# A change to a kernel

A Trainium2 kernel in raw Bass. Each change is traced through the code before it is run; then its result is given, and at the end why.

## The inputs

From the reference program:

~~~python
kernel_name = 'mk_flamingo_gated_d2_seqx_r4_8cc0fa'
~~~

The reference program's inputs, by name, type and shape:

~~~text
x: float32 [16, 256, 256]
ctx_1024: float32 [16, 256, 256]
mask_1xSxS2_ik0: int32 [1, 256, 256]
g_xattn: float32 [2]
g_ffn: float32 [2]
L0_xattn_Wq: float32 [256, 256]
L0_xattn_Wkv: float32 [256, 512]
L0_xattn_Wout: float32 [256, 256]
L0_ffn_W1: float32 [1024, 256]
L0_ffn_b1: float32 [1024]
L0_ffn_W2: float32 [256, 1024]
L0_ffn_b2: float32 [256]
L1_xattn_Wq: float32 [256, 256]
L1_xattn_bq: float32 [256]
L1_xattn_Wk: float32 [256, 256]
L1_xattn_bk: float32 [256]
L1_xattn_Wv: float32 [256, 256]
L1_xattn_bv: float32 [256]
L1_xattn_Wo: float32 [256, 256]
L1_xattn_bo: float32 [256]
L1_ffn_w_router: float32 [8, 256]
L1_ffn_w_up: float32 [8, 1024, 256]
L1_ffn_b_up: float32 [8, 1024]
L1_ffn_w_down: float32 [8, 256, 1024]
L1_ffn_b_down: float32 [8, 256]
~~~

## The kernel

This version passes the check below. Parts that the changes do not touch are left out, as marked.

~~~python
import concourse.bass as bass
from concourse import mybir
F32, F16, BF16 = mybir.dt.float32, mybir.dt.float16, mybir.dt.bfloat16
I32, U32 = mybir.dt.int32, mybir.dt.uint32
ALU, ACT = mybir.AluOpType, mybir.ActivationFunctionType
X = mybir.AxisListType.X
P = 128
NB, T, D = 16, 256, 256
NH, DH = 16, 16
FF = 1024
NE = 8
TT, DT, FT = T // P, D // P, FF // P
SLOT = 32
EPS = 1e-5
MASKED = -1.0e30
TILE = 256
NTOK = NB * T
TILES = (2 * NTOK + NE * (TILE - 1)) // TILE
REGION = NTOK + TILE
PIECE = 1024
# ... lines 21 to 27 left out
    def __init__(self, first, trip=None):
        self.first, self.trip = first, trip
        self.par = first % 2
# ... lines 31 to 45 left out
class Unit:
    def __init__(self, layer, batch):
        self.layer, self.batch = layer, batch
        self.first = unit_number(layer, batch.first)
    def count(self, per, off):
        n = per * self.first + off
        return n if self.batch.trip is None else self.batch.trip * (per * 2 * PER_TRIP) + n
SLOTS = {
    "prep": {"ln": 1, "ctx": 1, "norm": 2, "prep_z": 5, "prep_k": 7, "prep_q": 9, "prep_v": 10, "stack0": 12},
    "mid_a": {"evac1": 1, "late": 0, "mid_o0": 3, "mid_o1": 4, "ctx_load": 5, "mid_oT": 6, "mid_out": 8,
# ... lines 56 to 58 left out
              "piece1": 12, "stack1": 14, "send1": 15},
    "post": {"evac1": 1, "post_o0": 3, "post_o1": 4, "post_oT": 6, "post_out": 8, "post_normz": 9,
             "post_z": 11, "rows": 11, "post_logit": 13},
    "share": {"weights": 6},
# ... lines 63 to 75 stand in the diff
                dense=[(stage, b) for stage, b in dense.items() if 0 <= b < NB])
def half_slots(half):
    out = []
    if half["maxima"]:
        out.append((SHIFT_AT[0], "shift0", "shift", half["maxima"]))
    if half["sums"]:
        out.append((SHIFT_AT[1], "shift1", "shift", half["sums"]))
        out.append((EVAC_AT, "evac0", "evac", half["sums"]))
    for stage, b in half["dense"]:
        out += [(at, name, stage, b) for name, at in SLOTS[stage].items()]
# ... lines 86 to 93 stand in the diff
        plan.append((i, half((0, i), first_maxima, rank=i - 4, mid_b=i - 1, post=i - 3)))
        plan.append((i, half((1, i - 2), (0, i + 1) if i + 1 < NB else (1, NB - 2),
                             prep=i + 2, mid_a=i, share=i - 3)))
    plan.append((NB, half((1, NB - 2), None, rank=NB - 4, mid_b=NB - 1, post=NB - 3)))
    plan.append((NB, half(None, (1, NB - 1), post=NB - 2, rank_late=NB - 3)))
    plan.append((NB + 1, half((1, NB - 1), None, rank_late=NB - 2, experts=0)))
    plan.append((NB + 2, half(post=NB - 1)))
    plan.append((NB + 2, half(rank_late=NB - 1)))
    for (_, before), (_, after) in zip(plan, plan[1:]):
        after["tail"] = before["sums"]
    return plan
# ... lines 105 to 107 left out
    for _, half in PLAN:
        for _, name, stage, b in half_slots(half):
# ... lines 110 to 116 left out
class Use:
    def __init__(self, name, key, trip):
        n = USE[name, key]
        self.bank = n % SPARE
        self.n = n // SPARE
        self.trip = trip
    def count(self, back=0):
        n = self.n + 1 - back
        return n if self.trip is None else self.trip * (USES_PER_TRIP // SPARE) + n
def rr(ap, pattern, **kw):
    return ap.rearrange(pattern, **kw)
def build(nc, a, out):
# ... lines 129 to 135 left out
    keep = lambda name, shape, dt: nc.alloc_sbuf_tensor(name, shape, dt)[:]
    ident = keep("ident", [P, P], F32)
    ident_b = keep("ident_b", [P, P], BF16)
    before = keep("before", [P, P], BF16)
    ones_b = keep("ones_b", [P, P], BF16)
    ones_f = keep("ones_f", [P, P], F32)
# ... lines 142 to 148 left out
    class Carver:
        def __init__(self, at=0):
            self.at = at
        def __call__(self, shape, dt):
            n = 1
            for d in shape[1:]:
                n *= d
            words = n if dt in (F32, I32, U32) else n // 2
            assert self.at + words <= ARENA, (self.at, words)
            v = arena[0:shape[0], self.at:self.at + words]
            self.at += words
            v = v if dt == F32 else v.bitcast(dt)
            letters = "abcdef"[:len(shape) - 1]
            if len(letters) > 1:
                v = v.rearrange(f"p ({' '.join(letters)}) -> p {' '.join(letters)}",
                                **{c: d for c, d in zip(letters[1:], shape[2:])})
            return v
    sb = Carver()
    stacks = [[[sb([P, NH, T], F16) for p in range(2)] for w in range(2)] for l in range(2)]
    q_st, k_st = ([stacks[l][w] for l in range(2)] for w in range(2))
# ... lines 169 to 172 left out
    wqkv = [sb([P, 2, 3, DT, D], F16) for l in range(2)]
    wo = [sb([P, 2, DT, D], F16) for l in range(2)]
    w1 = sb([P, DT, FF], F16)
    w2 = sb([P, FT, D], F16)
    wr = sb([P, 2, DT, NE], F16)
# ... lines 178 to 181 left out
    mask = sb([P, 2, TT, T], BF16)
    x_in = sb([P, TT, D], F32)
    x_res = sb([P, TT, D], F32)
# ... lines 185 to 188 left out
    stats = {k: sb([P, TT, 6], F32) for k in ("prep", "mid", "post")}
    mv = {k: sb([P, TT, 2], F32) for k in ("prep", "mid", "post")}
    ve = {k: sb([P, TT], F32) for k in ("prep", "mid", "post")}
    rstd = {k: sb([P, TT], F32) for k in ("prep", "mid", "post")}
    z = {k: sb([P, TT, D], F32) for k in ("prep", "mid", "post")}
    zT = {k: sb([P, 2, DT, T], F16) for k in ("prep", "mid", "post")}
    ctx_f = sb([P, DT, T], F32)
# ... lines 196 to 203 left out
    rden = [sb([P, NH], F32) for tt in range(TT)]
# ... lines 205 to 223 left out
    piece_f = sb([P, PIECE], F32)
    piece_h = sb([P, 2, PIECE], F16)
    psum = nc.alloc_psum_tensor("psum", [P, 8, 512], F32)[:]
# ... lines 227 to 229 left out
    spare = [psum[:, 8 - SPARE + k, :] for k in range(SPARE)]
    S = {}
    def s(name):
        if name not in S:
            S[name] = sem(name)
        return S[name]
# ... lines 236 to 241 left out
        use = Use(name, b.first, b.trip)
        return s(f"spare_read{use.bank}"), use.count()
    class Links:
        def __init__(self, eng, name, per, batch):
            self.eng, self.name, self.per, self.batch, self.k = eng, name, per, batch, 0
        def link(self, ins, alone=False):
            self.k += 1
            ins.then_inc(s(self.name), 1)
            self.eng.wait_ge(s(self.name), self.batch.lin(self.per, self.k))
            if alone:
                apart(self.eng, self.batch.lin(self.per, self.k))
# ... lines 253 to 260 left out
        for head in range(NH):
# ... lines 262 to 281 left out
        for step, half in PLAN:
# ... lines 283 to 288 left out
        for step, half in PLAN:
# ... lines 290 to 299 left out
    class Tensor(Idle):
        def __init__(self, pe):
            self.pe = pe
        def claim(self, use):
            if due(use.count(1)):
                self.pe.wait_ge(s(f"spare_read{use.bank}"), use.count(1))
            return spare[use.bank]
        def filled(self, ins, use):
            ins.then_inc(s(f"spare_full{use.bank}"), 1)
        def maximum(self, u, head):
            pe, l, b = self.pe, u.layer, u.batch
            if head == 0:
                pe.wait_ge(s(f"stack_in{l}{b.par}"), b.pair(128, 128))
            if due(u.count(NH, head - 1)):
                pe.wait_ge(s("smax_done"), u.count(NH, head - 1))
            bank = s_ps[head % 2]
            q, k = q_st[l][b.par], k_st[l][b.par]
            for tt in range(TT):
                if l:
                    nc.tensor.matmul(bank[:, tt * T:(tt + 1) * T], ident_b, mask[:, 0, tt, :], start=True, stop=False)
                last = nc.tensor.matmul(bank[:, tt * T:(tt + 1) * T], q[0:64, head, tt * P:(tt + 1) * P],
                                        k[0:64, head, :], start=not l, stop=True)
            last.then_inc(s("scores_ready"), 1)
        def sum(self, u, head):
# ... lines 324 to 329 stand in the diff
            q, k = q_st[l][b.par], k_st[l][b.par]
# ... lines 331 to 338 stand in the diff
        def tail(self, u, head):
            self.weigh(u, head)
        def weigh(self, u, head):
            pe = self.pe
            slot, group = head % 4, head // 4
            if head % 8 == 0:
                if due(u.count(1, 0)):
                    pe.wait_ge(s(f"sums_read{head // 8}"), u.count(1, 0))
            pe.wait_ge(s("probs_ready"), u.count(NH, head + 1))
            dst = pv_ps[slot * SLOT:(slot + 1) * SLOT, group // 2, (group % 2) * T:(group % 2 + 1) * T]
            va = v_aug[u.layer][u.batch.par]
            for kt in range(TT):
# ... lines 351 to 353 left out
        def shift(self, u, g, use):
            bank = self.claim(use)
            self.pe.wait_ge(s("smax_done"), u.count(NH, 8 * g + 8))
# ... lines 357 to 367 left out
        def project(self, use, w, act):
            bank = self.claim(use)
            for m in range(DT):
                terms = [(i, j, dt) for i, j in ((0, 0), (0, 1), (1, 0)) for dt in range(DT)]
                for n, (i, j, dt) in enumerate(terms):
                    last = nc.tensor.matmul(bank[:, m * T:(m + 1) * T], w[:, i, dt, m * P:(m + 1) * P],
                                            act[:, j, dt, :], start=n == 0, stop=n == len(terms) - 1)
            self.filled(last, use)
        def project_rows(self, use, w, act):
            bank = self.claim(use)
            for tt in range(TT):
                terms = [(i, j, dt) for i, j in ((0, 0), (0, 1), (1, 0)) for dt in range(DT)]
                for n, (i, j, dt) in enumerate(terms):
                    last = nc.tensor.matmul(bank[:, tt * D:(tt + 1) * D], act[:, i, dt, tt * P:(tt + 1) * P],
                                            w[:, j, dt, :], start=n == 0, stop=n == len(terms) - 1)
            self.filled(last, use)
        def dense(self, kind, what, b, use):
# ... lines 385 to 391 stand in the diff
                l = 0 if kind == "prep" else 1
                if what == "q":
                    act = zT[kind]
                    pe.wait_ge(*read_use("prep_z" if kind == "prep" else "mid_z1", b))
                else:
                    act = ctx[b.par] if l == 0 else ctx_late
                    pe.wait_ge(*((s("ctx_ready"), b.lin(1, 1)) if l == 0 else (s("ctx_late_in"), b.lin(16, 16))))
                w = wqkv[l][:, :, "qkv".index(what)]
                (self.project_rows if what == "v" else self.project)(use, w, act)
            elif what in ("o0", "o1"):
                for k in range(2):
                    pe.wait_ge(s(f"sums_read{k}"), Unit(int(kind == "post"), b).count(1, 1))
                tt = int(what[1])
                bank = self.claim(use)
                for g in range(4):
                    last = nc.tensor.transpose(bank[:, g * P:(g + 1) * P], sums[:, g, tt * P:(tt + 1) * P], ident)
                self.filled(last, use)
            elif what == "oT":
                pe.wait_ge(*read_use(kind + "_o0", b))
                pe.wait_ge(*read_use(kind + "_o1", b))
                self.transposes(use, att)
            elif what == "out":
                pe.wait_ge(*read_use(kind + "_oT", b))
# ... lines 415 to 420 stand in the diff
                    ft = 2 * c + m
                    for n in range(2 * DT):
                        last = nc.tensor.matmul(bank[:, m * T:(m + 1) * T], w1[:, n % DT, ft * P:(ft + 1) * P],
                                                zT["mid"][:, n // DT, n % DT, :], start=n == 0, stop=n == 2 * DT - 1)
                self.filled(last, use)
            elif what in ("down0", "down1"):
# ... lines 427 to 429 left out
                bank = self.claim(use)
                for n in range(2 * FT):
                    last = nc.tensor.matmul(bank[:, 0:D], h[:, n // FT, n % FT, tt * P:(tt + 1) * P],
                                            w2[:, n % FT, :], start=n == 0, stop=n == 2 * FT - 1)
                self.filled(last, use)
            elif what == "logit":
                pe.wait_ge(*read_use("post_z", b))
# ... lines 437 to 452 left out
    class Scalar(Idle):
        def __init__(self, act):
            self.act = act
        def sum(self, u, head):
            if due(u.count(NH, head - 3)):
                self.act.wait_ge(s("weighed"), u.count(NH, head - 3))
            self.act.wait_ge(s("scoresT_ready"), u.count(NH, head + 1))
            nc.scalar.activation(rr(probs[head % 4], "p a b -> p (a b)"), st_ps[head % 2], ACT.Exp,
                                 scale=DH ** -0.5).then_inc(s("probs_ready"), 1)
        def keep_context(self, b):
            self.act.wait_ge(s("ctx_ready"), b.lin(1, 1))
            self.act.dma_start(ctx_late, ctx[b.par]).then_inc(s("ctx_late_in"), 16)
        def evac(self, u, k):
            self.act.wait_ge(s("weighed"), u.count(NH, 8 * k + 8))
            nc.scalar.activation(rr(sums[:, 2 * k:2 * k + 2], "p a b -> p (a b)"), pv_ps[:, k, :], ACT.Copy
                                 ).then_inc(s(f"sums_read{k}"), 1)
        def full(self, use):
            self.act.wait_ge(s(f"spare_full{use.bank}"), use.count())
            return spare[use.bank]
        def dense(self, kind, what, b, use):
# ... lines 473 to 494 left out
            elif what == "v":
                l = int(kind == "mid")
                bank = self.full(use)
                nc.scalar.activation(v_aug[l][b.par][:, :, :, 0:DH],
                                     bank.rearrange("p (t h d) -> p t h d", t=TT, h=NH), ACT.Copy).then_inc(read, 1)
# ... lines 500 to 516 left out
    def nc_hi(act, src, dst, bias, name):
        if bias is None:
            nc.scalar.activation(rr(dst, "p a b -> p (a b)"), src, ACT.Copy).then_inc(s(name), 1)
# ... lines 520 to 524 left out
    class Vector(Idle):
# ... lines 526 to 528 left out
        def maximum(self, u, head):
            self.dve.wait_ge(s("scores_ready"), u.count(NH, head + 1))
            nc.vector.reduce_max(smax[u.layer][:, :, head:head + 1],
                                 s_ps[head % 2].rearrange("p (t k) -> p t k", t=TT), X).then_inc(s("smax_done"), 1)
        def full(self, use):
            self.dve.wait_ge(s(f"spare_full{use.bank}"), use.count())
            return spare[use.bank]
        def shift(self, u, g, use):
            bank = self.full(use)
            if due(u.count(16, 0)):
                self.dve.wait_ge(s(f"shift_in{g}"), u.count(16, 0))
            nc.vector.tensor_copy(shift[g], bank[0:8, 0:T]).then_inc(s(f"spare_read{use.bank}"), 1)
        def lo(self, b, use, hi_name, src_bias, hi, lo, ready):
# ... lines 542 to 551 left out
            last.then_inc(s(f"spare_read{use.bank}"), 1)
        def moments(self, links, kind, x, name):
# ... lines 554 to 558 left out
            nc.vector.tensor_scalar(ve[kind].unsqueeze(2), m[:, :, 1:2], EPS, None, ALU.add
                                    ).then_inc(s("var_" + name), 1)
        def norm(self, kind, x, name, b):
            self.dve.wait_ge(s("rstd_" + name), b.lin(1, 1))
            for tt in range(TT):
                last = nc.vector.tensor_scalar(z[kind][:, tt, :], x[:, tt, :], mv[kind][:, tt, 0:1],
                                               rstd[kind][:, tt:tt + 1], ALU.subtract, ALU.mult)
# ... lines 566 to 572 stand in the diff
                links.done()
            elif what == "norm":
                self.norm(kind, x_in, "prepz", b)
            elif what == "normz" and kind == "mid":
# ... lines 577 to 590 left out
            elif what in ("o0", "o1"):
# ... lines 592 to 596 left out
                nc.vector.tensor_tensor(att[:, tt, :].rearrange("p (h c) -> p h c", c=DH), bank[:, :, 0:DH],
                                        rden[tt].unsqueeze(2).broadcast_to([P, NH, DH]), ALU.mult
                                        ).then_inc(s(f"spare_read{use.bank}"), 1)
# ... lines 600 to 602 left out
            elif what == "out" and kind == "mid":
                bank = self.full(use)
                dve.wait_ge(s("x_res_in"), b.lin(16, 16))
                nc.vector.scalar_tensor_tensor(rr(x1, "p a b -> p (a b)"), bank, gates[:, 0:1],
                                               rr(x_res, "p a b -> p (a b)"), ALU.mult, ALU.add
                                               ).then_inc(s(f"spare_read{use.bank}"), 1)
                dve.wait_ge(s(f"spare_read{use.bank}"), use.count())
# ... lines 610 to 612 left out
            elif what.startswith("up"):
                c = int(what[2])
                dve.wait_ge(s(f"spare_read{use.bank}"), use.count())
                nc.vector.tensor_tensor(h[:, 1, 2 * c:2 * c + 2, :], h_f[c % 2], h[:, 0, 2 * c:2 * c + 2, :],
                                        ALU.subtract).then_inc(s("h_lo_ready"), 1)
            elif what in ("down0", "down1"):
# ... lines 619 to 623 left out
                nc.vector.scalar_tensor_tensor(x2[:, tt, :], bank[:, 0:D], gates[:, 2:3], x1[:, tt, :],
                                               ALU.mult, ALU.add).then_inc(s(f"spare_read{use.bank}"), 1)
# ... lines 626 to 631 left out
            elif what == "out" and kind == "post":
# ... lines 633 to 636 left out
                nc.vector.scalar_tensor_tensor(rr(x3, "p a b -> p (a b)"), bank, gates[:, 1:2],
                                               rr(x2b[b.par], "p a b -> p (a b)"), ALU.mult, ALU.add
                                               ).then_inc(s(f"spare_read{use.bank}"), 1)
                dve.wait_ge(s(f"spare_read{use.bank}"), use.count())
# ... lines 641 to 644 left out
            elif what == "logit":
# ... lines 646 to 653 left out
                last.then_inc(s(f"spare_read{use.bank}"), 1)
                nc.vector.tensor_tensor(gap.unsqueeze(2), top[:, :, 1:2], top[:, :, 0:1],
                                        ALU.subtract).then_inc(s("gap_ready"), 1)
                dve.wait_ge(s(f"spare_read{use.bank}"), use.count())
# ... lines 658 to 666 left out
            elif what == "weights":
                dve.wait_ge(s("ratio_ready"), b.lin(1, 1))
                if due(b.pair(64, 0)):
                    dve.wait_ge(s(f"scattered{b.par}"), b.pair(64, 0))
# ... lines 671 to 683 left out
            elif what == "rank":
# ... lines 685 to 689 left out
                nc.vector.tensor_tensor(new, bank[:, 2 * NE:3 * NE], old, ALU.add).then_inc(s(f"spare_read{use.bank}"), 1)
                dve.wait_ge(s(f"spare_read{use.bank}"), use.count())
# ... lines 692 to 701 left out
    class Pool(Idle):
# ... lines 703 to 708 left out
        def dense(self, kind, what, b, use):
            pool = self.pool
            if what == "ctx":
# ... lines 712 to 714 left out
                pool.wait_ge(s("ctx_in"), b.lin(16, 16))
                apart(pool, b.lin(16, 16))
                c = ctx[b.par]
                nc.gpsimd.tensor_copy(c[:, 0], ctx_f).then_inc(s("ctx_hi"), 1)
                pool.wait_ge(s("ctx_hi"), b.lin(1, 1))
                apart(pool, b.lin(1, 1))
                nc.gpsimd.tensor_tensor(c[:, 1], ctx_f, c[:, 0], ALU.subtract).then_inc(s("ctx_ready"), 1)
# ... lines 722 to 725 left out
            elif what == "normz" and kind == "mid":
                pool.wait_ge(s("z_ready_midz"), b.lin(1, 1))
                apart(pool, b.lin(1, 1))
                nc.gpsimd.tensor_tensor(x1, x1, b2, ALU.add).then_inc(s("x1b_ready"), 1)
# ... lines 730 to 733 left out
            elif what == "rows":
                pool.wait_ge(s("z_ready_postz"), b.lin(1, 1))
                apart(pool, b.lin(1, 1))
                if due(b.pair(64, 0)):
                    pool.wait_ge(s(f"scattered{b.par}"), b.pair(64, 0))
                apart(pool, b.pair(64, 0))
                nc.gpsimd.tensor_copy(rows[b.par][0][:, :, 0:D], z[kind])
                nc.gpsimd.tensor_copy(rows[b.par][1][:, :, 0:D], z[kind]).then_inc(s("rows_copied"), 1)
            elif what == "x2b":
# ... lines 743 to 747 left out
                nc.gpsimd.tensor_tensor(x2b[b.par], x2, bo, ALU.add).then_inc(s("x2b_ready"), 1)
            elif what in ("piece0", "piece1"):
                k = int(what[-1])
                if due(b.lin(32, 16 * (k + 1))):
                    pool.wait_ge(s("piece_in"), b.lin(32, 16 * (k + 1)))
# ... lines 753 to 756 left out
                nc.gpsimd.tensor_copy(piece_h[:, 0, :], piece_f).then_inc(s("piece_hi"), 1)
# ... lines 758 to 761 left out
            elif what == "rank":
# ... lines 763 to 766 left out
                for tt in range(TT):
                    for k in range(2):
# ... lines 769 to 771 left out
                        ).then_inc(s(f"scattered{b.par}"), 16)
    def load_expert(sp, e):
        for which in range(2):
            sp.dma_start(rr(w_exp[:, e, which], "p i w -> p (i w)"), split_dram[e, which].rearrange("p i k w -> p i (k w)")
                         ).then_inc(s(f"expert_in{e}"), 16)
    class Sync(Idle):
        def __init__(self, sp):
            self.sp = sp
        def shift(self, u, g, use):
            self.sp.wait_ge(s(f"spare_read{use.bank}"), use.count())
# ... lines 782 to 784 left out
        def stage(self, l, b, use):
            sp = self.sp
            sp.wait_ge(s(f"spare_read{use.bank}"), use.count())
            apart(sp, use.count())
            sp.dma_start(qk_dram[l][b.par].rearrange("w i (m p) t -> p (w i m) t", p=P),
                         rr(qk[l], "p w i m t -> p (w i m) t")).then_inc(s(f"qk_out{l}"), 16)
# ... lines 791 to 799 left out
        def load_ctx(self, b):
            self.sp.wait_ge(s("ctx_ready"), b.lin(1, 1))
            apart(self.sp, b.lin(1, 1))
            if b.trip is not None or b.first + 1 < NB:
                self.sp.dma_start(ctx_f, a["ctxT"][b.lin(1, 1)].rearrange("(c p) t -> p c t", p=P)
                                  ).then_inc(s("ctx_in"), 16)
        def piece(self, b, k):
# ... lines 807 to 810 left out
            if k == 0:
                src = (a["w_up"], a["w_down"])[which][b.pair(1)][:, PIECE:]
            elif b.trip is None and b.first == NB - 1:
                return
            else:
                src = (a["w_down"], a["w_up"])[which][b.pair(1, which)][:, :PIECE]
            sp.dma_start(piece_f, src).then_inc(s("piece_in"), 16)
        def dense(self, kind, what, b, use):
            sp = self.sp
            if what == "ctx" and b.trip is None and b.first < 2:
                self.load_ctx(b)
            elif what == "load" and (b.trip is not None or b.first + 2 < NB):
                self.load_ctx(b.back(-2))
            elif kind == "prep" and what == "q":
                self.stage(0, b, use)
            elif what == "stack0":
                self.stack(0, b)
            elif kind == "mid" and what == "q":
# ... lines 829 to 834 stand in the diff
                if b.trip is not None or b.first + 1 < NB:
                    sp.dma_start(x_res, a["x"][b.lin(1, 1)].rearrange("(c p) d -> p c d", p=P)
                                 ).then_inc(s("x_res_in"), 16)
            elif what == "norm":
                sp.wait_ge(s("z_ready_prepz"), b.lin(1, 1))
                apart(sp, b.lin(1, 1))
                if b.trip is not None or b.first + 1 < NB:
                    sp.dma_start(x_in, a["x"][b.lin(1, 1)].rearrange("(c p) d -> p c d", p=P)
                                 ).then_inc(s("x_in"), 16)
# ... lines 844 to 848 left out
            elif what in ("send0", "send1"):
                self.piece(b, int(what[-1]))
            elif kind == "post" and what == "out":
                sp.wait_ge(s("var_postz"), b.lin(1, 1))
# ... lines 853 to 887 stand in the diff
                     (ld_rows[0][:, 1, :], a["b2"].partition_broadcast(P)),
                     (ld_rows[1][:, 0, :], a["bo"].partition_broadcast(P)),
# ... lines 890 to 913 stand in the diff
            nc.gpsimd.memset(half_f, -0.5)
            nc.gpsimd.iota(experts_f, [[1, NE]], base=0, channel_multiplier=0, allow_small_or_imprecise_dtypes=True)
            nc.gpsimd.iota(taken[0], [[REGION, NE]], base=0, channel_multiplier=0, allow_small_or_imprecise_dtypes=True)
            nc.gpsimd.iota(tile_n, [[1, TILES]], base=0, channel_multiplier=0, allow_small_or_imprecise_dtypes=True)
            nc.gpsimd.iota(target, [[P, TT]], base=0, channel_multiplier=1, allow_small_or_imprecise_dtypes=True)
            pool.wait_ge(s("fill"), 2)
            nc.gpsimd.affine_select(out=ident, in_=ident, pattern=[[-1, P]], compare_op=ALU.not_equal, fill=1.0,
                                    base=0, channel_multiplier=1).then_inc(s("fill"), 1)
            nc.gpsimd.affine_select(out=before, in_=before, pattern=[[1, P]], compare_op=ALU.is_gt, fill=0.0,
                                    base=0, channel_multiplier=-1).then_inc(s("fill"), 1)
            pool.wait_ge(s("fill"), 4)
            nc.gpsimd.tensor_copy(ident_b, ident)
            for p in range(2):
                for l in range(2):
                    nc.gpsimd.memset(v_aug[l][p], 1.0)
                for k in range(2):
# ... lines 930 to 972 stand in the diff
    ends = [keep(f"ends{k}", [1, NE], F32) for k in range(2)]
    passed = keep("passed", [1, TILES, NE], F32)
    passed_n = keep("passed_n", [1, TILES, NE], F32)
    expert_f = keep("expert_f", [1, TILES], F32)
    start_f = keep("start_f", [1, TILES], F32)
    base_f = keep("base_f", [1, TILES], F32)
    expert_i = keep("expert_i", [1, TILES], I32)
    base_i = keep("base_i", [1, TILES], I32)
    pad_i = keep("pad_i", [1, NE], I32)
    last_taken = taken[NB % 2]
    def make_tables(dve):
        steps = [0]
        def link(ins):
            steps[0] += 1
            ins.then_inc(s("table_dve"), 1)
            dve.wait_ge(s("table_dve"), steps[0])
# ... lines 989 to 1014 left out
    def write_pads(sp):
        sp.wait_ge(s("pads_known"), 1)
        sp.wait_ge(s("table_dve"), 2)
        for e in range(NE):
            at = sp.value_load(pad_i[0:1, e:e + 1], min_val=0, max_val=NE * REGION)
# ... lines 1020 to 1024 left out
    with nc.Block() as block:
        @block.sync
        def _(sp):
            run_plan(sp, Sync(sp))
            write_pads(sp)
            sp.wait_ge(s("x3_out"), 16 * NB)
            sp.wait_ge(s("piece_out"), 16 * 2 * NB)
        @block.gpsimd
        def _(pool):
            run_plan(pool, Pool(pool))
            for p in range(2):
                pool.wait_ge(s(f"scattered{p}"), 64 * NB // 2)
        @block.scalar
        def _(act):
            run_plan(act, Scalar(act))
        @block.vector
        def _(dve):
            run_plan(dve, Vector(dve))
            make_tables(dve)
        @block.tensor
        def _(pe):
            run_plan(pe, Tensor(pe))
# ... lines 1047 to 1062 left out
    class Tile:
        def __init__(self, first, trip=None):
            self.first, self.trip, self.par = first, trip, first % 2
        def lin(self, per, off=0):
            n = per * self.first + off
            return n if self.trip is None else self.trip * (2 * per) + n
        def pair(self, per, off=0):
            n = per * (self.first // 2) + off
            return n if self.trip is None else self.trip * per + n
    def tile_loop(eng, step):
        def at(n, trip=None):
# ... lines 1074 to 1086 left out
    with nc.Block() as block:
        @block.sync
        def _(sp):
            for e in range(FIRST_EXPERTS):
                sp.wait_ge(s(f"expert_in{e}"), 32)
                nc.sync.sem_inc(s("experts_in"), 1)
            for e in range(FIRST_EXPERTS, NE):
                sp.wait_ge(s("rows_turned"), e - FIRST_EXPERTS + 1)
                load_expert(sp, e)
                if e == FIRST_EXPERTS:
                    sp.dma_start(bd, a["b_down"].partition_broadcast(P)).then_inc(s("bd_in"), 16)
                sp.wait_ge(s(f"expert_in{e}"), 32)
                nc.sync.sem_inc(s("experts_in"), 1)
        @block.tensor
        def _(pe):
            def step(t, after, prev):
                if after:
                    p = after.par
                    pe.wait_ge(s(f"got_in{p}"), after.pair(16, 16))
                    if due(after.lin(1, -1)):
                        pe.wait_ge(s("rT_ready"), after.lin(1, -1))
# ... lines 1108 to 1144 left out
        @block.scalar
        def _(act):
            def load(t):
                p = t.par
                if due(t.lin(1, -1)):
                    act.wait_ge(s("meta_ready"), t.lin(1, -1))
                where = bass.ds(t.lin(1), 1) if t.trip is not None else slice(t.first, t.first + 1)
                base = act.value_load(base_i[0:1, where], min_val=0, max_val=(NE + 1) * REGION - TILE)
                act.dma_start(got[p], sorted_dram[bass.ds(base, TILE), :].rearrange("(c p) w -> p c w", p=P)
                              ).then_inc(s(f"got_in{p}"), 16)
            def step(t, after, prev):
# ... lines 1156 to 1166 stand in the diff
                        act.wait_ge(s("up_ready"), t.lin(4, c + 1))
                        if due(t.lin(4, c - 1)):
                            act.wait_ge(s("g_lo_ready"), t.lin(4, c - 1))
                        if due(t.lin(1, -1)):
                            act.wait_ge(s("down_ready"), t.lin(1, -1))
                        for m in range(2):
                            ft = 2 * c + m
                            for to in (g_f[c % 2][:, m, :], g[t.par][:, 0, ft, :]):
                                last = nc.scalar.activation(to, up_bank(c)[:, m * TILE:(m + 1) * TILE], ACT.Gelu,
                                                            bias=rr(bu, "p e f -> p (e f)")[:, bass.ds(e * FT + ft, 1)])
                        last.then_inc(s("gelu_done"), 1)
            tile_loop(act, step)
        @block.gpsimd
        def _(pool):
            def step(t, after, prev):
                if prev:
                    p = prev.par
                    pool.wait_ge(s("y_ready"), prev.lin(1, 1))
                    apart(pool, prev.lin(1, 1))
                    for tt in range(TT):
                        nc.gpsimd.indirect_dma_start(
                            y_dram, bass.IndirectOffsetOnAxis(ap=aim[p][tt], axis=0), y[p][:, tt, :], None,
                            bounds_check=2 * NTOK - 1, oob_is_err=False).then_inc(s(f"y_out{p}"), 16)
            tile_loop(pool, step)
            for p in range(2):
                pool.wait_ge(s(f"y_out{p}"), 32 * ((TILES + 1 - p) // 2))
        @block.vector
        def _(dve):
            def step(t, after, prev):
                if after:
                    p = after.par
                    dve.wait_ge(s("rT_hi"), after.lin(1, 1))
                    nc.vector.tensor_tensor(rr(rT[p][:, 1], "p a b -> p (a b)"), z_bank(p),
                                            rr(rT[p][:, 0], "p a b -> p (a b)"), ALU.subtract
                                            ).then_inc(s("rT_ready"), 1)
                if t:
                    for c in range(4):
                        dve.wait_ge(s("gelu_done"), t.lin(4, c + 1))
                        nc.vector.tensor_tensor(g[t.par][:, 1, 2 * c:2 * c + 2, :], g_f[c % 2],
                                                g[t.par][:, 0, 2 * c:2 * c + 2, :], ALU.subtract
                                                ).then_inc(s("g_lo_ready"), 1)
                if prev:
                    p = prev.par
                    e = expert_of(dve, prev)
                    if due(prev.pair(32, 0)):
                        dve.wait_ge(s(f"y_out{p}"), prev.pair(32, 0))
                    dve.wait_ge(s("down_ready"), prev.lin(1, 1))
                    if prev.trip is None and prev.first == 0:
                        dve.wait_ge(s("bd_in"), 16)
                    for tt in range(TT):
                        last = nc.vector.tensor_tensor(y[p][:, tt, :], y_bank(p)[:, tt * D:(tt + 1) * D],
                                                       rr(bd, "p e d -> p (e d)")[:, bass.ds(e * D, D)], ALU.add)
                    last.then_inc(s("y_read"), 1)
                    dve.wait_ge(s("y_read"), prev.lin(1, 1))
                    for tt in range(TT):
                        nc.vector.tensor_copy(aim[p][tt], meta[p][:, tt, 1:2])
                        last = nc.vector.tensor_scalar(y[p][:, tt, :], y[p][:, tt, :], meta[p][:, tt, 0:1], None,
                                                       ALU.mult)
                    last.then_inc(s("y_ready"), 1)
                if after:
                    if prev:
                        dve.wait_ge(s("y_ready"), prev.lin(1, 1))
                    nc.vector.tensor_copy(meta[after.par], got[after.par][:, :, D:D + 2]).then_inc(s("meta_ready"), 1)
            tile_loop(dve, step)
# ... lines 1231 to 1236 left out
    dst = flat(out.rearrange("b t d -> (b t) d"))
    with nc.Block() as block:
        @block.sync
        def _(sp):
            for n in range(chunks):
                p = n % 2
                if due(16 * (n // 2)):
                    sp.wait_ge(s(f"out_done{p}"), 16 * (n // 2))
                for k in range(3):
                    sp.dma_start(terms[p][k], srcs[k][:, n * CH * D:(n + 1) * CH * D]).then_inc(s(f"terms_in{p}"), 16)
        @block.scalar
        def _(act):
            for n in range(chunks):
                p = n % 2
                act.wait_ge(s("summed"), 2 * n + 2)
                act.dma_start(dst[:, n * CH * D:(n + 1) * CH * D], terms[p][0]).then_inc(s(f"out_done{p}"), 16)
            for p in range(2):
                act.wait_ge(s(f"out_done{p}"), 16 * ((chunks + 1 - p) // 2))
        @block.vector
        def _(dve):
            for n in range(chunks):
                p = n % 2
                dve.wait_ge(s(f"terms_in{p}"), 48 * (n // 2 + 1))
                for k in (1, 2):
                    nc.vector.tensor_tensor(terms[p][0], terms[p][0], terms[p][k], ALU.add).then_inc(s("summed"), 1)
                    dve.wait_ge(s("summed"), 2 * n + k)
def kernel(x, ctx_1024, mask_1xSxS2_ik0, g_xattn, g_ffn, L0_xattn_Wq, L0_xattn_Wkv, L0_xattn_Wout, L0_ffn_W1,
# ... lines 1264 to 1271 left out
    mask = n(mask_1xSxS2_ik0)
# ... lines 1273 to 1294 left out
~~~

## The check

Each version is built for the chip and then run in the instruction-level simulator with its race detector on. The run must end, and the outputs must be finite and agree with the reference within bounds. A version can fail by a data race, a semaphore race, a deadlock, NaN or inf, wrong values, a read of memory that it has not written, or a refusal by the build. The simulator fills memory that was never written with NaN and refuses most reads of bytes that still belong to an earlier tile. The race detector takes semaphore waits and drains, with what follows from them, as order. Queue order serves between TensorE's matmuls and transposes, except in the row-tile case below; on another engine it does not order a compute instruction's write after an earlier compute instruction's read, whatever the distance. It also counts as data races, when nothing orders them, two engines on one PSUM bank and 32-partition quadrant, reads included; two matmuls from different row tiles of one tiling mode into one bank and quadrant; and two Pool instructions in which different Q7 cores both read or both write the same 16 partitions, the cores being counted from each operand's start partition. A wait on an engine's compute instruction covers its earlier compute instructions. Most reads of SBUF or PSUM bytes last written under another tensor's name are refused, padding included.

## Change 1, to the kernel above

~~~diff
--- before.py
+++ after.py
@@ -63,13 +63,15 @@
     "rank": {"post_rank": 0},
     "rank_late": {"weights": 5, "post_rank": 7},
     "experts": {"preload": 3},
+    "ternary_a": {"magnitudes": 4, "total": 8},
+    "ternary_b": {"w1": 5, "w2": 9},
 }
 SHIFT_AT = {0: 9, 1: 1}
 EVAC_AT = 11
 SPARE = 2
 BANK_USES = {"prep_z", "prep_q", "prep_k", "prep_v", "mid_o0", "mid_o1", "mid_k", "mid_oT", "mid_v", "mid_out",
              "mid_z", "mid_up0", "mid_up1", "mid_up2", "mid_up3", "mid_down0", "mid_down1", "mid_z1", "mid_q",
-             "post_o0", "post_o1", "post_oT", "post_out", "post_z", "post_logit", "post_rank"}
+             "total", "post_o0", "post_o1", "post_oT", "post_out", "post_z", "post_logit", "post_rank"}
 def half(sums=None, maxima=None, **dense):
     inside = lambda unit: unit if unit and 0 <= unit[1] < NB else None
     return dict(sums=inside(sums), maxima=inside(maxima), tail=None,
@@ -86,8 +88,8 @@
     out.sort(key=lambda s: s[0])
     return out
 def whole_plan():
-    plan = [(-1, half(prep=0)), (-1, half(maxima=(0, 0), prep=1)),
-            (0, half((0, 0), (0, 1))), (0, half((0, 1), prep=2, mid_a=0)),
+    plan = [(-1, half(prep=0)), (-1, half(maxima=(0, 0), prep=1, ternary_a=0)),
+            (0, half((0, 0), (0, 1), ternary_b=0)), (0, half((0, 1), prep=2, mid_a=0)),
             (1, half(None, (0, 2), mid_b=0)), (1, half(None, (1, 0), prep=3, mid_a=1))]
     for i in range(2, NB):
         first_maxima = (1, i - 2) if i > 2 else None
@@ -324,6 +326,8 @@
             pe, l, b = self.pe, u.layer, u.batch
             if head % 8 == 0:
                 pe.wait_ge(s(f"shift_in{head // 8}"), u.count(16, 16))
+            if head == 0 and l and b.trip is None and b.first < 2:
+                pe.wait_ge(s(f"minus1_in{b.par}"), 32)
             if due(u.count(NH, head - 1)):
                 pe.wait_ge(s("probs_ready"), u.count(NH, head - 1))
             bank = st_ps[head % 2]
@@ -331,8 +335,8 @@
             for kt in range(TT):
                 if l:
                     nc.tensor.matmul(bank[:, kt * T:(kt + 1) * T], ident_b, mask[:, 1, kt, :], start=True, stop=False)
-                last = nc.tensor.matmul(bank[:, kt * T:(kt + 1) * T], k[:, head, kt * P:(kt + 1) * P],
-                                        q[:, head, :], start=not l, stop=True)
+                last = nc.tensor.matmul(bank[:, kt * T:(kt + 1) * T], k[0:65, head, kt * P:(kt + 1) * P],
+                                        q[0:65, head, :], start=not l, stop=True)
             last.then_inc(s("scoresT_ready"), 1)
             if head >= 2:
                 self.weigh(u, head - 2)
@@ -385,7 +389,11 @@
             pe = self.pe
             if use is None:
                 return
-            if what in ("z", "z1"):
+            if what == "total":
+                pe.wait_ge(s("magnitudes_ready"), 1)
+                bank = self.claim(use)
+                self.filled(nc.tensor.matmul(bank[:, 0:2], ones_f, part, start=True, stop=True), use)
+            elif what in ("z", "z1"):
                 pe.wait_ge(s("z_ready_" + kind + what), b.lin(1, 1))
                 self.transposes(use, z[kind])
             elif what in ("q", "k", "v"):
@@ -415,6 +423,8 @@
                 self.project_rows(use, wo[int(kind == "post")], oT)
             elif what.startswith("up"):
                 c = int(what[2])
+                if b.trip is None and b.first == 0:
+                    pe.wait_ge(s("ternary"), 7)
                 pe.wait_ge(*read_use("mid_z", b))
                 bank = self.claim(use)
                 for m in range(2):
@@ -566,7 +576,28 @@
             last.then_inc(s("z_ready_" + name), 1)
         def dense(self, kind, what, b, use):
             dve = self.dve
-            if what == "ln":
+            if what == "magnitudes":
+                dve.wait_ge(s("w12_in"), 32)
+                for k in range(2):
+                    last = nc.vector.tensor_reduce(part[:, k:k + 1], ld_w[k], X, ALU.add, apply_absolute_value=True)
+                last.then_inc(s("magnitudes_ready"), 1)
+            elif what == "total":
+                nc.vector.tensor_scalar(total, self.full(use)[:, 0:2], 1.0 / (D * FF), EPS, ALU.mult, ALU.add
+                                        ).then_inc(s(f"spare_read{use.bank}"), 1)
+                dve.wait_ge(s(f"spare_read{use.bank}"), use.count())
+                nc.vector.reciprocal(scale, total).then_inc(s("ternary"), 1)
+            elif what in ("w1", "w2"):
+                k = int(what[1]) - 1
+                src, dst = ld_w[k], rr((w1, w2)[k], "p a b -> p (a b)")
+                to_integer = 1.5 * 2.0 ** 23
+                dve.wait_ge(s("ternary"), 1 + 3 * k)
+                nc.vector.tensor_scalar(src, src, scale[:, k:k + 1], to_integer, ALU.mult, ALU.add
+                                        ).then_inc(s("ternary"), 1)
+                dve.wait_ge(s("ternary"), 2 + 3 * k)
+                nc.vector.tensor_scalar(src, src, -to_integer, 1.0, ALU.add, ALU.min).then_inc(s("ternary"), 1)
+                dve.wait_ge(s("ternary"), 3 + 3 * k)
+                nc.vector.tensor_scalar(dst, src, -1.0, None, ALU.max).then_inc(s("ternary"), 1)
+            elif what == "ln":
                 dve.wait_ge(s("x_in"), b.lin(16, 16))
                 links = Links(dve, "ln_prep", 2, b)
                 self.moments(links, kind, x_in, "prepz")
@@ -829,6 +860,9 @@
                 self.stage(1, b, use)
             elif what == "stack1":
                 self.stack(1, b)
+                if b.trip is None and b.first < 2:
+                    for g in range(2):
+                        sp.dma_start(k_st[1][b.par][64:65, 8 * g:8 * g + 8, :], minus).then_inc(s(f"minus1_in{b.par}"), 16)
             elif kind == "mid" and what == "out":
                 sp.wait_ge(s(f"spare_read{use.bank}"), use.count())
                 apart(sp, use.count())
@@ -853,35 +887,43 @@
                 apart(sp, b.lin(1, 1))
                 sp.dma_start(x3_dram.rearrange("(b c p) d -> b p c d", p=P, c=TT)[b.index], x3
                              ).then_inc(s("x3_out"), 16)
-    ld = Carver()
+    ld = Carver(2 * NH * T)
     ld_qkv = ld([P, 6, DT, D], F32)
     ld_o = ld([P, 2, DT, D], F32)
-    ld_w1 = ld([P, DT * FF], F32)
-    ld_w2 = ld([P, FT * D], F32)
-    assert ld.at <= 2 * 2 * 2 * NH * T // 2
+    ld_w = [ld([P, DT * FF], F32) for k in range(2)]
+    assert ld.at <= 4 * NH * T
     ld_mask = rr(probs[0], "p a b -> p (a b)").bitcast(I32).rearrange("p (c k) -> p c k", c=TT)
     ld_maskT = rr(probs[1], "p a b -> p (a b)").bitcast(I32).rearrange("p (c k) -> p c k", c=TT)
     ld_wr = probs[2][:, 0, 0:DT * NE].rearrange("p (c e) -> p c e", c=DT)
     ld_rows = x2b
-    part = rden[0][:, 0:2]
-    total = rden[0][:, 2:4]
-    scale = rden[0][:, 4:6]
+    minus = keep("minus", [NH // 2, T], F16)
+    part = keep("part", [P, 2], F32)
+    total = keep("total", [P, 2], F32)
+    scale = keep("scale", [P, 2], F32)
     gate_raw = keep("gate_raw", [P, 4], F32)
     tile_n = keep("tile_n", [1, TILES], F32)
+    halves_of = lambda src: src.rearrange("(c p) n -> p c n", p=P)
     with nc.Block() as block:
         @block.sync
         def _(sp):
-            loads = [(ld_w1.rearrange("p (c f) -> p c f", c=DT), a["w1T"].rearrange("(c p) f -> p c f", p=P)),
-                     (ld_w2.rearrange("p (c d) -> p c d", c=FT), a["w2T"].rearrange("(c p) d -> p c d", p=P))]
-            for i, name in enumerate(("wq0", "wk0", "wv0", "wq1", "wk1", "wv1")):
-                loads.append((ld_qkv[:, i], a[name].rearrange("(c p) n -> p c n", p=P)))
-            for i, name in enumerate(("wo0", "wo1")):
-                loads.append((ld_o[:, i], a[name].rearrange("(c p) n -> p c n", p=P)))
-            loads.append((ld_mask, a["mask"][0].rearrange("(c p) k -> p c k", p=P)))
-            loads.append((ld_maskT, a["maskT"][0].rearrange("(c p) k -> p c k", p=P)))
-            loads.append((ld_wr, a["wrT"].rearrange("(c p) e -> p c e", p=P)))
-            for dst, src in loads:
-                sp.dma_start(dst, src).then_inc(s("weights_in"), 16)
+            sp.dma_start(x_in, halves_of(a["x"][0])).then_inc(s("x_in"), 16)
+            sp.dma_start(ctx_f, halves_of(a["ctxT"][0])).then_inc(s("ctx_in"), 16)
+            for l in range(2):
+                for w, name in enumerate(("wq", "wk", "wv")):
+                    sp.dma_start(ld_qkv[:, 3 * l + w], halves_of(a[f"{name}{l}"])).then_inc(s(f"wqkv_in{l}"), 16)
+            for l in range(2):
+                sp.dma_start(ld_o[:, l], halves_of(a[f"wo{l}"])).then_inc(s("wo_in"), 16)
+            sp.dma_start(ld_wr, halves_of(a["wrT"])).then_inc(s("wo_in"), 16)
+            sp.dma_start(ld_mask, halves_of(a["mask"][0])).then_inc(s("mask_in"), 16)
+            sp.dma_start(ld_maskT, halves_of(a["maskT"][0])).then_inc(s("mask_in"), 16)
+            for k, name in enumerate(("w1T", "w2T")):
+                sp.dma_start(ld_w[k].rearrange("p (c n) -> p c n", n=(FF, D)[k]), halves_of(a[name])
+                             ).then_inc(s("w12_in"), 16)
+            sp.dma_start(x_res, halves_of(a["x"][0])).then_inc(s("x_res_in"), 16)
+            sp.dma_start(piece_f, a["w_up"][0][:, :PIECE]).then_inc(s("piece_in"), 16)
+            sp.wait_ge(s("minus_in"), 16 * 4)
+        @block.scalar
+        def _(act):
             small = [(gate_raw[:, 0:2], a["g_xattn"].partition_broadcast(P)),
                      (gate_raw[:, 2:4], a["g_ffn"].partition_broadcast(P)),
                      (ld_rows[0][:, 0, :], a["b2"].partition_broadcast(P)),
@@ -890,24 +932,21 @@
                      (ld_rows[1][:, 1, :], a["bo"].partition_broadcast(P)),
                      (b1, a["b1"]), (bqkv, a["bqkv"]), (bu, a["b_up"])]
             for dst, src in small:
-                sp.dma_start(dst, src).then_inc(s("weights_in"), 16)
-            for dst, name in ((x_in, "x_in"), (x_res, "x_res_in")):
-                sp.dma_start(dst, a["x"][0].rearrange("(c p) d -> p c d", p=P)).then_inc(s(name), 16)
-            sp.dma_start(ctx_f, a["ctxT"][0].rearrange("(c p) t -> p c t", p=P)).then_inc(s("ctx_in"), 16)
-            sp.dma_start(piece_f, a["w_up"][0][:, :PIECE]).then_inc(s("piece_in"), 16)
-        all_in = 16 * 22
-        @block.scalar
-        def _(act):
-            act.wait_ge(s("weights_in"), all_in)
+                act.dma_start(dst, src).then_inc(s("small_in"), 16)
+            act.wait_ge(s("minus_made"), 1)
+            for p in range(2):
+                for g in range(2):
+                    act.dma_start(k_st[0][p][64:65, 8 * g:8 * g + 8, :], minus).then_inc(s("minus_in"), 16)
+            for l in range(2):
+                act.wait_ge(s(f"wqkv_in{l}"), 48)
+                for w in range(3):
+                    nc.scalar.activation(wqkv[l][:, 0, w], ld_qkv[:, 3 * l + w], ACT.Copy).then_inc(s("w_hi"), 1)
+            act.wait_ge(s("small_in"), 16 * 9)
             nc.scalar.activation(gates, gate_raw, ACT.Tanh).then_inc(s("gates_ready"), 1)
-        @block.tensor
-        def _(pe):
-            pe.wait_ge(s("ones"), 1)
-            pe.wait_ge(s("abs_sums"), 1)
-            nc.tensor.matmul(spare[0][:, 0:2], ones_f, part, start=True, stop=True).then_inc(s("abs_total"), 1)
         @block.gpsimd
         def _(pool):
-            nc.gpsimd.memset(ones_f, 1.0).then_inc(s("ones"), 1)
+            nc.gpsimd.memset(minus, -1.0).then_inc(s("minus_made"), 1)
+            nc.gpsimd.memset(ones_f, 1.0)
             nc.gpsimd.memset(ident, 0.0).then_inc(s("fill"), 1)
             nc.gpsimd.memset(before, 1.0).then_inc(s("fill"), 1)
             nc.gpsimd.memset(ones_b, 1.0)
@@ -930,43 +969,24 @@
                     nc.gpsimd.memset(rows[p][k], 0.0)
         @block.vector
         def _(dve):
-            dve.wait_ge(s("weights_in"), all_in)
-            nc.vector.tensor_reduce(part[:, 0:1], ld_w1, X, ALU.add, apply_absolute_value=True)
-            nc.vector.tensor_reduce(part[:, 1:2], ld_w2, X, ALU.add, apply_absolute_value=True
-                                    ).then_inc(s("abs_sums"), 1)
-            steps = [0]
-            def link(ins):
-                steps[0] += 1
-                ins.then_inc(s("setup_dve"), 1)
-                dve.wait_ge(s("setup_dve"), steps[0])
             for l in range(2):
                 for w in range(3):
-                    nc.vector.tensor_copy(wqkv[l][:, 0, w], ld_qkv[:, 3 * l + w])
+                    dve.wait_ge(s("w_hi"), 3 * l + w + 1)
+                    nc.vector.tensor_tensor(wqkv[l][:, 1, w], ld_qkv[:, 3 * l + w], wqkv[l][:, 0, w], ALU.subtract)
+            dve.wait_ge(s("wo_in"), 48)
+            for l in range(2):
                 nc.vector.tensor_copy(wo[l][:, 0], ld_o[:, l])
-            link(nc.vector.tensor_copy(wr[:, 0], ld_wr))
+            nc.vector.tensor_copy(wr[:, 0], ld_wr).then_inc(s("wo_hi"), 1)
+            dve.wait_ge(s("wo_hi"), 1)
             for l in range(2):
-                for w in range(3):
-                    nc.vector.tensor_tensor(wqkv[l][:, 1, w], ld_qkv[:, 3 * l + w], wqkv[l][:, 0, w], ALU.subtract)
                 nc.vector.tensor_tensor(wo[l][:, 1], ld_o[:, l], wo[l][:, 0], ALU.subtract)
             nc.vector.tensor_tensor(wr[:, 1], ld_wr, wr[:, 0], ALU.subtract)
+            dve.wait_ge(s("mask_in"), 32)
             for i, m in enumerate((ld_mask, ld_maskT)):
                 nc.vector.tensor_scalar(mask[:, i], m, 0.0, MASKED, ALU.is_equal, ALU.mult)
             dve.wait_ge(s("gates_ready"), 1)
             nc.vector.tensor_scalar(b2, ld_rows[0], gates[:, 2:3], None, ALU.mult)
             nc.vector.tensor_scalar(bo, ld_rows[1], gates[:, 1:2], None, ALU.mult)
-            dve.wait_ge(s("abs_total"), 1)
-            link(nc.vector.tensor_scalar(total, spare[0][:, 0:2], 1.0 / (D * FF), EPS, ALU.mult, ALU.add))
-            link(nc.vector.reciprocal(scale, total))
-            to_integer = 1.5 * 2.0 ** 23
-            for i, (src, dst) in enumerate(((ld_w1, rr(w1, "p a b -> p (a b)")), (ld_w2, rr(w2, "p a b -> p (a b)")))):
-                link(nc.vector.tensor_scalar(src, src, scale[:, i:i + 1], to_integer, ALU.mult, ALU.add))
-                link(nc.vector.tensor_scalar(src, src, -to_integer, 1.0, ALU.add, ALU.min))
-                link(nc.vector.tensor_scalar(dst, src, -1.0, None, ALU.max))
-            for l in range(2):
-                for p in range(2):
-                    nc.vector.memset(rr(q_st[l][p], "p a b -> p (a b)").bitcast(U32), 0)
-                    link(nc.vector.memset(rr(k_st[l][p], "p a b -> p (a b)").bitcast(U32), 0))
-                    nc.vector.memset(k_st[l][p][64:65], -1.0)
     pad = rr(h, "p a b c -> p (a b c)").bitcast(F32)[:, 0:TT * ROW].rearrange("p (t w) -> p t w", t=TT)
     count = keep("count", [1, NE], F32)
     tiles = keep("tiles", [1, NE], F32)
@@ -1156,11 +1176,11 @@
                 if after:
                     if after.trip is None and after.first == 0:
                         load(after)
+                    if after.trip is not None or after.first + 1 < TILES:
+                        load(Tile(after.first + 1, after.trip))
                     act.wait_ge(s("rows_turned"), after.lin(1, 1))
                     nc.scalar.activation(rr(rT[after.par][:, 0], "p a b -> p (a b)"), z_bank(after.par), ACT.Copy
                                          ).then_inc(s("rT_hi"), 1)
-                if after and (after.trip is not None or after.first + 1 < TILES):
-                    load(Tile(after.first + 1, after.trip))
                 if t:
                     e = expert_of(act, t)
                     for c in range(4):
~~~

### Trace

1. Hunks in order.
- `SLOTS` gains `ternary_a` (magnitudes 4, total 8) and `ternary_b` (w1 5, w2 9). `BANK_USES` gains `total`, and the plan places both stages for batch 0 in its second and third halves.
- PE `sum`: contraction goes from 128 rows to `0:65`, and layer 1 batches 0 and 1 wait `minus1_in` >= 32.
- PE `dense`: a `total` matmul, and `up` of batch 0 waits `ternary` >= 7.
- DVE `dense`: magnitudes, total, w1, w2.
- SP `stack1`: two DMAs of `minus` into row 64 of `k_st[1]`.
- Setup: `ld` moves to arena word `2 * NH * T`; new tensors `minus`, `part`, `total`, `scale`; semaphores are split per group of loads; the weights' hi copies go to ACT; stack memsets go away.
- Tile loop: ACT's prefetch `load` moves ahead of the `rows_turned` wait.

2. Arena overlap. Each stack is 16*256/2 = 2048 words. In carve order, layer 0 holds 0..8191; layer 1 has q at 8192 and 10240, k at 12288 and 14336. `ld` starts at 8192: `ld_qkv` takes 3072 to 11264, `ld_o` 1024 to 12288, `ld_w[0]` 2048 to 14336, `ld_w[1]` to 16384. The assertion limit 4*4096 = 16384 is met exactly. So `ld_w[k]` is `k_st[1][k]`, and layer 0 is free from the start.

3. Can `stack1` or its `minus` DMA overwrite `ld_w` while DVE still uses it? On SP, `stage(1, b, use)` under mid `q` waits `spare_read` of that use before the layer 1 stack is fetched. That use projects z1, which stands behind the down and up work of the batch; for batch 0, PE executes `pe.wait_ge(s("ternary"), 7)` before `up`. The seventh increment is the last op of w2 and covers its predecessors. Batch 1 comes later on the same queues. The q area held `ld_qkv` and `ld_o`, whose readers end in the setup block. The overlap is ordered.

4. Are rows 64 and up initialised? The zero memsets are gone, so rows 65..127 are no longer zeroed; `k[0:65...]` and `q[0:65...]` no longer touch them, and `maximum` reads `0:64`. Row 64 of q comes from the shift DMA, and `sum` waits `shift_in` for each group of eight heads. Row 64 of k in layer 0 comes from four ACT DMAs after `minus_made`; SP waits `minus_in` >= 64 before its block ends. Two DMAs of eight heads cover all 16 heads. The bodies of `stack` and of the shift DMA are left out; `maximum` using `0:64` agrees with a 64-row stack.

5. Layer 1 row 64: could `sum` be emitted without its wait, if batch 0 or 1 ran inside a loop trip? The test is `b.trip is None and b.first < 2`. Layer 1 sums of batches 0 and 1 are in plan steps 2 and 3. A step at i = 2 lacks rank (i-4), post and share (i-3); i = 3 lacks rank. A repeated body holding every stage can start at i = 4 at the earliest, where the sum is batch 2. The loop bounds themselves are left out, but the shape of the halves rules the bad case out. The count is 2 DMAs of 16 = 32, one semaphore per parity, and later batches find row 64 still -1.

6. New matmul shapes. 65 rows from partition 0 follow a 128-row `ident_b` matmul in the same bank; both begin at row 0, so no different row tile writes it. The added row multiplies q's shift by -1, as before; dropped rows contributed 0*0.

7. `minus` has shape [8, 256] and the destination `[64:65, 8 * g:8 * g + 8, :]` is [1, 8, 256]. Could the builder reject this? Element counts agree at 2048 and both are F16; partition 64 is dim 0 of the destination, as the Trainium skill's SBUF page requires. The shift DMA that would show the same idiom is left out. Some doubt remains.

8. Bank use `total`. In the second half the order is z 5, k 7, total 8, q 9, v 10 for prep of batch 1. Each claim waits the previous use's `spare_read`; `total` is filled by PE and read once by DVE, which makes the one increment. `USE` renumbers later uses consistently for all engines. PE waits `magnitudes_ready` from DVE slot 4, whose only wait is `w12_in` >= 32, from two setup DMAs. No cycle appears.

9. The `ternary` counter: reciprocal makes 1; w1 waits 1, 2, 3 and makes 2, 3, 4; w2 (k = 1) waits 4, 5, 6 and makes 5, 6, 7. Every read-after-write and in-place rewrite on DVE here has a semaphore. `total` gets its own wait on `spare_read`. Only DVE increments `ternary`. `ones_f` is set by Pool in the setup block, before the main one.

10. Setup counts. `wqkv_in{l}`: 3 DMAs, 48. `wo_in`: two wo plus wr, 48. `mask_in`: 32. `small_in`: nine entries, 144. `w_hi` reaches 6, with DVE waiting `3 * l + w + 1` for its own slice. `wo_hi` sits on the last of DVE's three copies and covers the earlier ones. `ld_rows` are read after `gates_ready`, which ACT raises after `small_in`. The removed `ones`, `abs_sums`, `abs_total` and `weights_in` lose their printed waits too. `w12_in`, `x_in`, `ctx_in` and `piece_in` remain waited on in the main block.

11. ACT's earlier prefetch. With after = k, `load(k+1)` overwrites `got` of parity k+1, last holding tile k-1. Its readers: DVE's meta copy, closed by `meta_ready` >= k inside `load`; PE's transposes, closed by `rows_turned` >= k, which ACT waited for in its previous step (`after.lin(1, 1)` with after = k-1). At k = 0 both loads go to fresh buffers; at k = 1, `load(2)` needs `meta_ready` 1 and `rows_turned` 1, both met the same way.

12. Deadlock there? `meta_ready` for tile k-1 comes at the end of DVE's step with after = k-1, whose ACT inputs are rT_hi(k-1) and the gelu of tile k-2, both already issued in ACT's step k-1. The printed PE waits are `got_in`, for a load that ACT issued before step k, and `rT_ready` with offset -1, older still. Part of PE's body is left out, but no printed wait leads back to ACT's step k.

13. Weighing. No fault follows from the printed lines. The riskiest new access is the reuse of `k_st[1]` as `ld_w` during the main block; `pe.wait_ge(s("ternary"), 7)` before `up`, followed by SP's `spare_read` wait in `stage`, orders it. Remaining risk lies in the left-out dispatch of the new stage names and the shape of the `minus` DMA. The forecast is a pass.

Verdict before the run: it passes the check (chance of passing: 83 in 100).

### Result

The version passed the check.

## Why change 1 passed

A near version failed with a semaphore race:

~~~text
SemaphoreRace: SP (I-280) increments semaphore 129:minus1_in from 32 to 48 and is not ordered after PE (I-7195)'s wait for it >= 32, which can be met by SP (I-240) (incremented it to 16), SP (I-241) (incremented it to 32) and also by SP (I-241) (incremented it to 32) and this update: on hardware the wait may pass after either.
~~~

From that version to this one:

~~~diff
--- before.py
+++ after.py
@@ -328,5 +328,5 @@
                 pe.wait_ge(s(f"shift_in{head // 8}"), u.count(16, 16))
             if head == 0 and l and b.trip is None and b.first < 2:
-                pe.wait_ge(s("minus1_in"), 32 * (b.first + 1))
+                pe.wait_ge(s(f"minus1_in{b.par}"), 32)
             if due(u.count(NH, head - 1)):
                 pe.wait_ge(s("probs_ready"), u.count(NH, head - 1))
@@ -863,5 +863,5 @@
                 if b.trip is None and b.first < 2:
                     for g in range(2):
-                        sp.dma_start(k_st[1][b.par][64:65, 8 * g:8 * g + 8, :], minus).then_inc(s("minus1_in"), 16)
+                        sp.dma_start(k_st[1][b.par][64:65, 8 * g:8 * g + 8, :], minus).then_inc(s(f"minus1_in{b.par}"), 16)
             elif kind == "mid" and what == "out":
                 sp.wait_ge(s(f"spare_read{use.bank}"), use.count())
~~~

The easiest place to break is the signalling of the layer 1 `minus` DMAs. SP issues two DMAs for batch 0 and two for batch 1, and PE's `sum` waits once per batch at `head == 0`.

In the near version all four increment one `minus1_in`, and PE waits for `32 * (b.first + 1)`. The message shows SP's I-280 raising that count from 32 to 48 with nothing ordering it after PE's wait for 32 or after both increments that the wait counts. Batch 0's wait could therefore be met by one DMA of its own plus one of batch 1's; the other half of row 64 might not have landed. The rule comes from the message, and the DMA page of the Trainium skill agrees: where DMAs in flight share a semaphore, a later one's increments can meet a wait meant for an earlier one before that one has landed.

Here the name is `s(f"minus1_in{b.par}")` on both sides. Batches 0 and 1 have different parities, `b.first < 2` admits no other batch, so each semaphore gets exactly 2 x 16 = 32 and is waited on for 32, its full total. No foreign increment exists.

The reuse of `k_st[1]` as `ld_w` is held by `pe.wait_ge(s("ternary"), 7)` before `up`, which precedes the bank use that SP's `stage(1, b, use)` waits on.

On a chip. No chip run of this version is shown, and a pass in the simulator leaves that open.

The trace in hindsight. Step 5 decided the matter the near version got wrong: "The count is 2 DMAs of 16 = 32, one semaphore per parity". It counted correctly but did not say why a shared semaphore would race.

Step 4 holds on layer 0: four DMAs, 64, waited by SP.

Step 11's words "both met the same way" hold: `load(2)` needs `meta_ready` 1 and `rows_turned` 1.

Recounted: `ld` runs 8192 + 3072 + 1024 + 2048 + 2048 = 16384; `small_in` 9 x 16 = 144; `ternary` 1 + 3 + 3 = 7. Step 1 is too broad: only the `wqkv` hi copies go to ACT, while those of `wo` and `wr` stay on DVE. Step 8's order leaves out `shift0` at slot 9, which also claims a spare bank in that half. Neither changes the verdict.

The pass settles step 7's doubt about the `[1, 8, 256]` destination as far as build and simulator go. Steps 4, 7, 11, 12 and 13 touched left-out bodies; step 5 inferred the loop's bounds.

To carry over. When a change adds DMAs whose completions are waited for in portions, check whether a later portion's DMA can increment the same semaphore while ordered neither after the earlier wait nor after the increments that wait counts; a semaphore per portion, waited on to its full total, closes it.
